# A change to a kernel

A Trainium2 kernel in raw Bass. Each change is traced through the code before it is run; then its result is given, and at the end why.

## The inputs

The reference program's inputs, by name, type and shape:

~~~text
L0_attn_a_u: float32 [16, 256, 128]
L0_attn_a_A_log: float32 [64]
L0_attn_a_D: float32 [128]
L0_attn_a_C_re: float32 [128, 64]
L0_attn_a_C_im: float32 [128, 64]
L0_attn_a_log_dt: float32 [128]
L0_attn_b_W_attn: float32 [768, 128]
L0_attn_b_W_proj: float32 [128, 512]
L0_ffn_Wg: float32 [128, 8]
L0_ffn_bg: float32 [8]
L0_ffn_W1: float32 [8, 128, 256]
L0_ffn_b1: float32 [8, 256]
L0_ffn_W2: float32 [8, 256, 128]
L0_ffn_b2: float32 [8, 128]
~~~

## The kernel

This version passes the check below. Parts that the changes do not touch are left out, as marked.

~~~python
import math
from contextlib import ExitStack
from dataclasses import dataclass
import numpy as np
import concourse.bass as bass
from concourse import mybir
F32 = mybir.dt.float32
F16 = mybir.dt.float16
U32 = mybir.dt.uint32
I32 = mybir.dt.int32
ALU = mybir.AluOpType
ACT = mybir.ActivationFunctionType
AX_X = mybir.AxisListType.X
P = 128
BATCH, SEQ, D = 16, 256, 128
HALVES = SEQ // P
TILES = BATCH * HALVES
# ... lines 18 to 20 left out
HEADS, SETS = 16, 4
HD = D // HEADS
# ... lines 23 to 25 left out
CONV_BATCHES = 4
CONV_CHUNKS = BATCH // CONV_BATCHES
CONV_TILES = CONV_BATCHES * HALVES
FFN_TILES = 4
FFN_CHUNKS = TILES // FFN_TILES
CH = FFN_TILES * P
QUADS, LANES = 4, 4
SLOT = 32
SCALE = 1.0 / math.sqrt(HD)
PAIRS = SETS // 2
TILE = 3 * BANK
BOTH = None
STEPS_Q = (((0, 0, 0), (1, 0, 0), (2, 1, BOTH)),
           ((2, 0, 0), (3, 0, 0), (0, 1, BOTH)),
           ((1, 1, BOTH), (3, 1, BOTH), (0, 0, 1)),
           ((1, 0, 1), (2, 0, 1), (3, 0, 1)))
# ... lines 42 to 48 stand in the diff
WSCALE = 64.0
W_MIN, W_MAX, B1_MAX = 2.0 ** -3, 2.0 ** 7, 2.0 ** 13
PRODUCTS = ((0, 0), (0, 1), (1, 0))
HRING = 4
LAG = 2
ERING = 8
ROWS = 2 * LANES * HD
def dft_constants():
    n = np.arange(SEQ)
    f = np.arange(SEQ)
    ang = 2.0 * np.pi * np.outer(f, n) / FREQ
    cos, sin = np.cos(ang), -np.sin(ang)
    nyq = np.cos(np.pi * n)
    sin_packed = sin.copy()
    sin_packed[0] = nyq
    forward = np.concatenate([cos, sin_packed])
# ... lines 65 to 90 left out
def build_in(nc, dr, out, ctx):
    def sb(name, shape, dt=F32, of=ctx):
        return of.enter_context(nc.sbuf_tensor(name, shape, dt))
    def sem(name):
        return ctx.enter_context(nc.semaphore(name))
    psum = ctx.enter_context(nc.psum_tensor("psum", [P, 8 * BANK], F32))
    def bank(n):
        return psum[:, n * BANK:(n + 1) * BANK]
    stream = sb("stream", [P, TILES, D])
    mixed = sb("mixed", [P, TILES, D])
# ... lines 101 to 115 left out
    in_bounds = sb("in_bounds", [P, P])
# ... lines 117 to 125 left out
    wproj = sb("wproj", [P, SETS, D])
# ... lines 127 to 144 left out
        spread = sb("spread", [P, ERING, P], of=own)
        ktap = sb("ktap", [P, HALVES, D], of=own)
        khat = sb("khat", [P, 5, D], of=own)
        prod = sb("prod", [P, 2, 4, BANK], of=own)
        yhat = sb("yhat", [P, 2, 4, BANK], of=own)
    with ExitStack() as own:
        at_x = sb("at_x", [P, 2, 2, SEQ], F16, of=own)
        parts = sb("parts", [P, 2, 2, SETS + 2, SEQ], F16, of=own)
        qstack = sb("qstack", [P, 2, QUADS, SETS, SEQ], F16, of=own)
        kstack = sb("kstack", [P, 2, QUADS, SEQ], F16, of=own)
        vstack = sb("vstack", [P, 2, HALVES, 2 * HD + HEADS * SLOT], of=own)
        with ExitStack() as inner:
            sb("prob_first_steps", [P, 2, TILE], of=inner)
            hidden_first = sb("hidden_first", [P, HRING, HBLK, CH], of=inner)
            hidden_parts_first = sb("hidden_parts_first", [P, HRING, 2, HBLK, CH], F16, of=inner)
# ... lines 160 to 166 stand in the diff
        hidden_parts_second = sb("hidden_parts_second", [P, HRING, 2, HBLK, CH], F16, of=own)
    with ExitStack() as own:
        hidden_whole = sb("hidden_whole", [P, HRING, HBLK, CH], of=own)
        gen_w1 = sb("gen_w1", [P, EXPERTS, HIDDEN], of=own)
        gen_w2 = sb("gen_w2", [P, EXPERTS * HBLK, D], of=own)
    with ExitStack() as own:
        gen_xt = sb("gen_xt", [P, SEQ], of=own)
        gen_qk = sb("gen_qk", [P, SETS + 1, SEQ], of=own)
        gen_v = sb("gen_v", [P, HALVES, D], of=own)
        q_h, k_h = sb("gen_q_head", [HD, SETS, SEQ], of=own), sb("gen_k_head", [HD, SEQ], of=own)
        v_h = sb("gen_v_head", [P, HALVES, HD], of=own)
        gen_masked = sb("gen_masked", [P, HALVES, SEQ], of=own)
        raw = sb("gen_scores", [P, SETS, HALVES, SEQ], of=own)
        peak, shift = sb("gen_peak", [P, SETS * HALVES], of=own), sb("gen_shift", [P, SETS * HALVES], of=own)
        weights = sb("gen_weights", [P, SETS * HALVES, SEQ], of=own)
        total, inv_total = sb("gen_total", [P, SETS * HALVES], of=own), sb("gen_inverse", [P, SETS * HALVES], of=own)
        turned_w = sb("gen_turned", [P, SETS, 4 * P], of=own)
        o_h = sb("gen_out", [P, SETS * HALVES, HD], of=own)
# ... lines 185 to 187 left out
    scratch = nc.dram_tensor("qk_parts", [2, ROWS, QUADS, SETS + 2, SEQ], F16, kind="Internal").ap()
    dq = nc.dram_tensor("gen_q", [BH, SETS, HD, SEQ], F32, kind="Internal").ap()
    dk = nc.dram_tensor("gen_k", [BH, HD, SEQ], F32, kind="Internal").ap()
    dv = nc.dram_tensor("gen_v_rows", [BH, SEQ, HD], F32, kind="Internal").ap()
    do = nc.dram_tensor("gen_o", [BH, SETS, SEQ, HD], F32, kind="Internal").ap()
# ... lines 193 to 211 left out
    conv_norm, expert_norm, mixed_norm = new_norm("conv"), new_norm("expert"), new_norm("mixed")
# ... lines 213 to 219 left out
    xt_up, xt_copied, xt_high, xt_low, logit_up, routed, gap_exp = (sem(n) for n in (
        "xt_up", "xt_copied", "xt_high", "xt_low", "logits_up", "routed", "gap_exp"))
# ... lines 222 to 225 left out
    STACK = 2 * 2 * LANES * 16
    ranged, range_up, counted, count_up, judged = (sem(n) for n in (
        "weight_ranged", "weight_range_up", "counted", "count_up", "judged"))
    zeroed, at_up, at_high, at_low, qkv_up, hi_done, lo_done, v_up, v_copied = (sem(n) for n in (
        "v_zeroed", "at_x_up", "at_x_high", "at_x_low", "qkv_up", "qk_high", "qk_low", "v_up", "v_copied"))
# ... lines 231 to 234 left out
    turned, inverted_den, o_normed, rows_up, in_count, projected, attn_done = (sem(n) for n in (
        "out_turned", "den_inverted", "out_normed", "rows_turned", "range_counted", "projected", "attn_done"))
# ... lines 237 to 251 left out
    first = Experts(0, False, stream, mixed, hidden_first, hidden_parts_first, w1, w2)
    second = Experts(FFN_CHUNKS, False, stream, mixed, hidden_second, hidden_parts_second, w1, w2)
    gen_first = Experts(2 * FFN_CHUNKS, True, stream, mixed, hidden_whole, None, gen_w1, gen_w2)
    gen_second = Experts(3 * FFN_CHUNKS, True, stream, mixed, hidden_whole, None, gen_w1, gen_w2)
    def vector_norm_stats(e, norm, i, x, t0, n):
        for t in range(t0, t0 + n):
            last = e.bn_stats(stats[:, t, :], x[:, t, :])
        last.then_inc(norm.stats, 1)
        e.wait_ge(norm.stats, i + 1)
        for t in range(t0, t0 + n):
            last = e.bn_aggr(meanvar[:, t, :], stats[:, t, :])
        last.then_inc(norm.agg, 1)
    def gpsimd_norm_rstd(e, norm, i, t0, n):
        e.wait_ge(norm.agg, i + 1)
        e.tensor_scalar(vareps[:, t0:t0 + n], meanvar[:, t0:t0 + n, 1], EPS, None, ALU.add).then_inc(norm.eps, 1)
# ... lines 267 to 278 stand in the diff
    def vector_conv_normed(e, ch):
        vector_norm_out(e, conv_norm, ch, stream, ch * CONV_TILES, CONV_TILES)
    def gpsimd_conv_rstd(e, ch):
        gpsimd_norm_rstd(e, conv_norm, ch, ch * CONV_TILES, CONV_TILES)
    def sync_loads(e):
        def load_x(i):
            tiles = slice(i * CONV_TILES, (i + 1) * CONV_TILES)
            e.dma_start(stream[:, tiles, :], x_tiles[:, tiles, :]).then_inc(s_x[i], 16)
        e.dma_start(a_log[:], dr["L0_attn_a_A_log"].rearrange("(a n) -> a n", a=1).to_broadcast([P, STATES]))\
         .then_inc(s_small, 16)
        e.dma_start(log_dt[:], dr["L0_attn_a_log_dt"].rearrange("(p a) -> p a", a=1)).then_inc(s_small, 16)
        e.dma_start(ramp[:], dr["c_ramp"]).then_inc(s_small, 16)
        e.dma_start(c_re[:], dr["L0_attn_a_C_re"]).then_inc(s_small, 16)
        e.dma_start(eye[:], dr["c_eye"]).then_inc(s_small, 16)
        e.dma_start(skip_d[:], dr["L0_attn_a_D"].rearrange("(p a) -> p a", a=1)).then_inc(s_small, 16)
# ... lines 294 to 303 left out
        e.dma_start(bg[:], dr["L0_ffn_bg"].rearrange("(a n) -> a n", a=1).to_broadcast([P, EXPERTS]))\
# ... lines 305 to 309 left out
        e.dma_start(wproj[:], dr["w_proj_rows"]).then_inc(s_attw, 16)
    def sync_keep(e):
        for ch in range(CONV_CHUNKS):
            tiles = slice(ch * CONV_TILES, (ch + 1) * CONV_TILES)
            e.wait_ge(conv_out, HALVES * (ch + 1))
            e.dma_start(kept_x[:, tiles], stream[:, tiles]).then_inc(s_kept, 16)
# ... lines 316 to 334 left out
    def vector_taps(e):
        e.wait_ge(dt_ready, 1)
        e.tensor_scalar(z[:], neg_a[:], dt[:, 0:1], -1.0, ALU.mult, ALU.mult).then_inc(z_ready, 1)
        e.wait_ge(s_small, SMALL)
        for n in range(STATES):
# ... lines 340 to 346 left out
            if n % 2:
                j = n // 2
                e.wait_ge(decayed, n + 1)
                if j < 2:
                    e.tensor_scalar(chain[:, j, :], decay[:, r, :], c_re[:, n:n + 1], None, ALU.mult)\
                     .then_inc(chained, 1)
                else:
                    e.wait_ge(chained, j - 1)
                    e.scalar_tensor_tensor(out=chain[:, j % 2, :], in0=decay[:, r, :], scalar=c_re[:, n:n + 1],
                                           in1=chain[:, j % 2, :], op0=ALU.mult, op1=ALU.add).then_inc(chained, 1)
            else:
                if n >= ERING:
                    e.wait_ge(tapped, (n - ERING) // 2 + 1)
                e.tensor_scalar(spread[:, r, :], eye[:], c_re[:, n:n + 1], None, ALU.mult).then_inc(spread_up, 1)
        e.wait_ge(chained, STATES // 2)
        e.tensor_tensor(chain[:, 0, 0:1], chain[:, 0, 0:1], skip_d[:], ALU.add).then_inc(skip_added, 1)
# ... lines 363 to 387 left out
    qkv_flat = mixed[:, TILES - (SETS + 2):TILES, :].rearrange("p t m -> p (t m)")
# ... lines 389 to 400 left out
    def gpsimd_low_weights(e, n):
        for i, (flat, (high, low)) in enumerate(CUTS):
            share = flat.shape[1] // CONV_CHUNKS
            cols = slice(n * share, (n + 1) * share)
# ... lines 405 to 420 left out
    def vector_products(e, ch):
        for f in range(2):
# ... lines 423 to 427 left out
            for n, (src, k) in enumerate(((re, f), (im, 2 + f), (re, 2 + f), (im, last_cos))):
                e.tensor_tensor(prod[:, f, n, :].rearrange("p (b m) -> p b m", m=D),
                                src.rearrange("p (b m) -> p b m", m=D),
                                khat[:, k:k + 1, :].to_broadcast([P, CONV_BATCHES, D]), ALU.mult)\
                 .then_inc(multiplied, 1)
    def gpsimd_combine(e, ch):
# ... lines 434 to 436 left out
        for f in range(2):
# ... lines 438 to 440 left out
            e.tensor_tensor(yhat[:, s, 2 + f, :], prod[:, f, 2, :], prod[:, f, 3, :], ALU.add).then_inc(combined, 1)
    def tensor_inverse(e, ch):
        e.wait_ge(combined, 4 * (ch + 1))
        for h in range(HALVES):
            if ch:
                e.wait_ge(conv_out, HALVES * (ch - 1) + h + 1)
            for i in range(4):
                last = e.matmul(bank(4 + h), inverse[:, i, h * P:(h + 1) * P], yhat[:, ch % 2, i, :], start=(i == 0),
                                stop=(i == 3))
            last.then_inc(inverted, 1)
    def vector_residual(e, ch):
        for h in range(HALVES):
            e.wait_ge(inverted, HALVES * ch + h + 1)
            half = stream[:, ch * CONV_TILES:(ch + 1) * CONV_TILES, :].rearrange("p (b h) m -> p h b m", h=HALVES)[:, h]
            e.tensor_tensor(half, bank(4 + h).rearrange("p (b m) -> p b m", m=D), half, ALU.add).then_inc(conv_out, 1)
    def bias_bank(m, ch):
# ... lines 457 to 463 stand in the diff
    def vector_route_normed(e, m, ch):
# ... lines 465 to 470 stand in the diff
        if n:
            e.wait_ge(combt_copied, n)
        for i in range(FFN_TILES):
            last = e.transpose(bank(6)[:, i * P:(i + 1) * P], normed[:, ch * FFN_TILES + i, :], eye[:])
        last.then_inc(xt_up, 1)
    def scalar_xt(e, m, ch):
        n, s = m.at + ch, ch % 2
        e.wait_ge(xt_up, n + 1)
        if n >= 2:
            e.wait_ge(hid_up, HBLK * EXPERTS * (n - 1))
        e.copy(xt[:, s, :], bank(6)).then_inc(xt_copied, 1)
        if not m.whole:
            e.copy(xt_parts[:, s, 0, :], bank(6)).then_inc(xt_high, 1)
    def gpsimd_xt_low(e, m, ch):
        s = ch % 2
        e.wait_ge(xt_high, m.at + ch + 1)
        e.tensor_tensor(xt_parts[:, s, 1, :], xt[:, s, :], xt_parts[:, s, 0, :], ALU.subtract).then_inc(xt_low, 1)
    def tensor_logits(e, m, ch):
        n, s = m.at + ch, ch % 2
        e.wait_ge(xt_copied, n + 1)
        if m is second and ch == 0:
# ... lines 492 to 498 left out
    def vector_top(e, m, ch):
        n, s = m.at + ch, ch % 2
        e.wait_ge(logit_up, n + 1)
        e.tensor_tensor(logits[:, s], bias_bank(m, ch)[:, 0:FFN_TILES * EXPERTS].rearrange("p (t e) -> p t e", e=EXPERTS),
                        bg[:].rearrange("p (a e) -> p a e", a=1).to_broadcast([P, FFN_TILES, EXPERTS]), ALU.add)\
# ... lines 504 to 517 left out
    def vector_combine(e, m, ch):
        n, s = m.at + ch, ch % 2
        at = STEPS * n
# ... lines 521 to 523 left out
        e.tensor_scalar(wpair[:, s, 1, :], gap[:, s, :], 1.0, None, ALU.add).then_inc(routed, 1)
        e.wait_ge(routed, at + 6)
        e.reciprocal(wpair[:, s, 0, :], wpair[:, s, 1, :]).then_inc(routed, 1)
        e.wait_ge(routed, at + 7)
        e.tensor_tensor(wpair[:, s, 1, :], wpair[:, s, 0, :], gap[:, s, :], ALU.mult).then_inc(routed, 1)
        for k in range(2):
            last = e.tensor_tensor(pick[:, s, k], expert_no[:],
                                   top_no[:, s, :, k:k + 1].to_broadcast([P, FFN_TILES, EXPERTS]), ALU.is_equal)
        last.then_inc(routed, 1)
        e.wait_ge(routed, at + 9)
        for k in range(2):
            last = e.tensor_tensor(pick[:, s, k], pick[:, s, k],
                                   wpair[:, s, k, :].rearrange("p (t a) -> p t a", a=1).to_broadcast(
                                       [P, FFN_TILES, EXPERTS]), ALU.mult)
# ... lines 538 to 541 left out
        e.tensor_tensor(comb[:, s], pick[:, s, 0], pick[:, s, 1], ALU.add).then_inc(routed, 1)
        e.wait_ge(routed, at + 11)
        e.tensor_scalar(comb_y[:, s], comb[:, s], 1.0 if m.whole else 1.0 / WSCALE, None, ALU.mult).then_inc(routed, 1)
# ... lines 545 to 567 left out
    def vector_base(e, m, ch):
        n, t0 = m.at + ch, ch * FFN_TILES
        e.wait_ge(base_up, n + 1)
        e.wait_ge(routed, STEPS * n + 12)
        e.tensor_tensor(m.y[:, t0:t0 + FFN_TILES, :], bias_bank(m, ch).rearrange("p (t m) -> p t m", m=D),
                        m.x[:, t0:t0 + FFN_TILES, :], ALU.add).then_inc(based, 1)
    def tensor_up(e, m, ch, ex):
# ... lines 575 to 578 left out
        for k in range(HBLK):
# ... lines 580 to 582 left out
            cols = slice(k * P, (k + 1) * P)
# ... lines 584 to 634 left out
    def vector_accumulate(e, m, ch, ex):
        s, i, t0 = ch % 2, (m.at + ch) * EXPERTS + ex, ch * FFN_TILES
        e.wait_ge(down_up, i + 1)
        if ex == 0:
            e.wait_ge(based, m.at + ch + 1)
        else:
            e.wait_ge(accum, i)
        for t in range(FFN_TILES):
            last = e.scalar_tensor_tensor(out=m.y[:, t0 + t, :], in0=bank(4 + i % 2)[:, t * P:(t + 1) * P],
                                          scalar=comb_y[:, s, t, ex:ex + 1], in1=m.y[:, t0 + t, :], op0=ALU.mult,
                                          op1=ALU.add)
        last.then_inc(accum, 1)
    def lagging(ch, ex):
        i = ch * EXPERTS + ex - LAG
        return divmod(i, EXPERTS) if i >= 0 else None
    TAIL = [divmod(FFN_CHUNKS * EXPERTS - LAG + i, EXPERTS) for i in range(LAG)]
    def vector_mixed_stats(e, ch):
        e.wait_ge(accum, EXPERTS * (ch + 1))
        vector_norm_stats(e, mixed_norm, ch, mixed, ch * FFN_TILES, FFN_TILES)
# ... lines 654 to 659 stand in the diff
    def vector_range(e, step):
        if step < EXPERTS:
            for n, part in enumerate((w1[:, 0, step, :],
                                      w2[:, 0, HBLK * step:HBLK * (step + 1), :].rearrange("p k d -> p (k d)"))):
                at = n * EXPERTS + step
                last = e.tensor_reduce(widest[:, at:at + 1], part, AX_X, ALU.max, apply_absolute_value=True)
            last.then_inc(ranged, 1)
        elif step == EXPERTS:
            e.wait_ge(ranged, EXPERTS)
            e.reduce_max(extent[:, 0:2], widest[:].rearrange("p (n e) -> p n e", n=2), AX_X)
            for at, part in ((2, wqkv_parts[:, 0].rearrange("p g d -> p (g d)")), (3, b1[:])):
                last = e.tensor_reduce(extent[:, at:at + 1], part, AX_X, ALU.max, apply_absolute_value=True)
            last.then_inc(ranged, 1)
        elif step == EXPERTS + 1:
            e.wait_ge(range_up, 1)
            e.reduce_max(extents[:], bank(7)[0:1, 0:4 * P].rearrange("a (n p) -> a n p", p=P), AX_X).then_inc(ranged, 1)
        elif step == EXPERTS + 2:
            e.wait_ge(ranged, EXPERTS + 2)
            e.tensor_scalar(within[:, 0:3], extents[:, 0:3], W_MIN * WSCALE, None, ALU.is_ge).then_inc(ranged, 1)
            e.wait_ge(ranged, EXPERTS + 3)
            e.scalar_tensor_tensor(out=within[:, 0:3], in0=extents[:, 0:3], scalar=W_MAX * WSCALE, in1=within[:, 0:3],
                                   op0=ALU.is_le, op1=ALU.mult)
            e.tensor_scalar(within[:, 3:4], extents[:, 3:4], B1_MAX, None, ALU.is_le).then_inc(ranged, 1)
# ... lines 683 to 694 left out
    def tensor_at_x(e, b):
        e.wait_ge(mixed_norm.out, HALVES * b // FFN_TILES + 1)
        if b == 0:
            e.wait_ge(based, FFN_CHUNKS - 1)
        elif b == 2:
            e.wait_ge(lo_done, 6)
        else:
            e.wait_ge(v_copied, max(1, b - 1))
        for h in range(HALVES):
            last = e.transpose(bank(at_bank(b))[:, h * P:(h + 1) * P], normed[:, HALVES * b + h, :], eye[:])
        last.then_inc(at_up, 1)
    def scalar_at_x_high(e, b):
        e.wait_ge(at_up, b + 1)
        e.copy(at_x[:, b % 2, 0, :], bank(at_bank(b))[:, 0:SEQ]).then_inc(at_high, 1)
    def vector_at_x_high(e, b):
        e.wait_ge(at_up, b + 1)
        e.wait_ge(v_up, b - 1)
        e.tensor_copy(at_x[:, b % 2, 0, :], bank(at_bank(b))[:, 0:SEQ]).then_inc(at_high, 1)
    def vector_at_x_low(e, b):
        e.wait_ge(at_high, b + 1)
        e.tensor_tensor(at_x[:, b % 2, 1, :], bank(at_bank(b))[:, 0:SEQ], at_x[:, b % 2, 0, :], ALU.subtract)\
         .then_inc(at_low, 1)
    def qkv_bank(b, j):
        return (6, 7, 6)[j] if b == 0 else 6
    def qkv_sets(j):
        return range(2 * j, min(2 * j + 2, SETS + 1))
    def tensor_qk(e, b, j):
        e.wait_ge(at_low, b + 1)
        if b == 0 and j == 0:
            e.wait_ge(xt_high, FFN_CHUNKS)
        elif b == 0 and j == 1:
# ... lines 726 to 733 stand in the diff
        for n, g in enumerate(qkv_sets(j)):
            for i, (w_part, x_part) in enumerate(PRODUCTS):
                last = e.matmul(to[:, n * SEQ:(n + 1) * SEQ], wqkv_parts[:, w_part, g, :], at_x[:, b % 2, x_part, :],
                                start=(i == 0), stop=(i == len(PRODUCTS) - 1))
        last.then_inc(qkv_up, 1)
    def qk_places(b, j, part):
        if j < 2:
            return parts[:, b % 2, part, 2 * j:2 * j + 2, :]
        blocks = parts[:, b % 2].rearrange("p h g t -> p (h g) t")
        at = (KEYS, SETS + 2 + SWAPPED) if part == 0 else (SWAPPED, SETS + 2 + KEYS)
        return blocks[:, at[0]:at[1] + 1:at[1] - at[0], :]
    def qk_source(b, j):
        if j < 2:
            return bank(qkv_bank(b, j)).rearrange("p (g t) -> p g t", t=SEQ)
        return bank(qkv_bank(b, j))[:, 0:SEQ].rearrange("p (a t) -> p a t", a=1).to_broadcast([P, 2, SEQ])
# ... lines 749 to 751 left out
    def vector_qk_high(e, b, j):
# ... lines 753 to 755 left out
        e.tensor_scalar(qk_places(b, j, 0), qk_source(b, j), 1.0 / WSCALE, None, ALU.mult).then_inc(hi_done, 1)
    def vector_qk_low(e, b, j):
        e.wait_ge(hi_done, 3 * b + j + 1)
        high = qk_places(b, j, 0) if j < 2 else parts[:, b % 2, 0, KEYS:KEYS + 1, :].to_broadcast([P, 2, SEQ])
        e.scalar_tensor_tensor(out=qk_places(b, j, 1), in0=qk_source(b, j), scalar=1.0 / WSCALE, in1=high, op0=ALU.mult,
                               op1=ALU.subtract).then_inc(lo_done, 1)
    def sync_stack(e, b):
        s = b % 2
        e.wait_ge(lo_done, 3 * (b + 1))
        if b >= 2:
            e.wait_ge(s_stack[s], STACK * (b // 2))
        for c in range(QUADS):
            e.dma_start(scratch[s].rearrange("(p h) c g t -> p h c (g t)", h=2)[:, :, c],
                        parts[c * SLOT:(c + 1) * SLOT, s].rearrange("p h g t -> p h (g t)")).then_inc(s_parts[s], 16)
        e.wait_ge(s_parts[s], 64 * (b // 2 + 1))
        if b >= 2:
            e.wait_ge(scored, STEPS_B * (b - 1))
        for lane in range(LANES):
            rows = scratch[s, 2 * HD * lane:2 * HD * (lane + 1)]
            for twice in range(2):
                at = slice(SLOT * lane + 2 * HD * twice, SLOT * lane + 2 * HD * (twice + 1))
                e.dma_start(qstack[at, s].rearrange("p c g t -> p c (g t)"),
                            rows[:, :, 0:SETS, :].rearrange("p c g t -> p c (g t)")).then_inc(s_stack[s], 16)
                e.dma_start(kstack[at, s], rows[:, :, KEYS + twice, :]).then_inc(s_stack[s], 16)
    def tensor_v(e, b):
        s = b % 2
        if b == 0:
            e.wait_ge(combt_copied, FFN_CHUNKS)
# ... lines 784 to 790 stand in the diff
                                wqkv_parts[:, w_part, SETS + 1, :], start=(i == 0), stop=(i == len(PRODUCTS) - 1))
        last.then_inc(v_up, 1)
    def v_places(b):
        return vstack[:, b % 2, :, 2 * HD:].rearrange("p h (n r) -> p h n r", r=SLOT)[:, :, :, 0:HD]
    def v_source():
        return bank(6)[:, 0:HALVES * D].rearrange("p (h n d) -> p h n d", n=HEADS, d=HD)
    def scalar_v_first(e):
        e.wait_ge(v_up, 1)
        e.wait_ge(zeroed, 3)
        e.mul(v_places(0), v_source(), 1.0 / WSCALE).then_inc(v_copied, 1)
    def vector_v(e, b):
        e.wait_ge(v_up, b + 1)
        if b >= 2:
            e.wait_ge(weighed, STEPS_B * (b - 1))
        e.tensor_scalar(v_places(b), v_source(), 1.0 / WSCALE, None, ALU.mult).then_inc(v_copied, 1)
    def step_of(n):
        return n // STEPS_B, n // 4 % QUADS, n % 4
    def tensor_scores(e, n):
# ... lines 809 to 818 left out
        for i, (lane, keys, pair) in enumerate(STEPS_Q[t]):
            at = slice(SLOT * lane, SLOT * (lane + 1))
# ... lines 821 to 834 left out
    def gpsimd_mask(e, n):
# ... lines 836 to 838 left out
        if t < 2:
            e.affine_select(blocks[:, 0:3:2], blocks[:, 0:3:2], [[0, 2], [0, 2], [1, P]], ALU.is_ge, 0.0, base=0,
                            channel_multiplier=-1)
            e.affine_select(blocks[:, 4:6], blocks[:, 4:6], [[0, 2], [0, 2], [1, P]], ALU.is_ge, 0.0, base=0,
                            channel_multiplier=-1).then_inc(masked, 1)
        elif t == 2:
            e.affine_select(blocks[:, 0:5], blocks[:, 0:5], [[0, 5], [0, 2], [1, P]], ALU.is_ge, 0.0, base=0,
                            channel_multiplier=-1).then_inc(masked, 1)
        else:
            e.affine_select(blocks[:, 0:5:2], blocks[:, 0:5:2], [[0, 3], [0, 2], [1, P]], ALU.is_ge, 0.0, base=0,
# ... lines 849 to 854 left out
    def tensor_weigh(e, n):
        b, c, t = step_of(n)
        keys, pair, needs = SUMS_Q[t]
        if n % STEPS_B == 0:
            e.wait_ge(v_copied, b + 1)
        if n == 0:
            e.wait_ge(based, FFN_CHUNKS)
        elif t == 0:
            e.wait_ge(turned, n // 4)
        e.wait_ge(masked, n - t + needs + 1)
        to = bank(7) if keys == 0 else bank(7)[:, SEQ:2 * SEQ]
        for lane in range(LANES):
            first = SLOT * (c * LANES + lane) + 2 * HD * (1 - pair)
            last = e.matmul(to[SLOT * lane:SLOT * (lane + 1)], vstack[:, b % 2, keys, first:first + SLOT],
                            weights_of(n - t, lane, keys, pair), start=(t == 0), stop=(t == 3))
        last.then_inc(weighed, 1)
    def vector_turn(e, t):
        b, c, _ = step_of(4 * t)
        r = t % 2
        e.wait_ge(weighed, 4 * (t + 1))
# ... lines 875 to 926 stand in the diff
    def vector_count(e):
        e.wait_ge(count_up, 1)
        e.reduce_sum(good[0:1, 0:1], bank(6)[0:1, 0:P], AX_X).then_inc(counted, 1)
    def tensor_count(e):
        e.wait_ge(combt_copied, 2 * FFN_CHUNKS)
        e.wait_ge(counted, 1)
        e.transpose(bank(6)[0:1, 0:P], good[:, 1:2], eye[:]).then_inc(count_up, 1)
    def vector_judge(e):
        e.wait_ge(counted, 2)
        e.tensor_scalar(bad_scores[:], good[0:1, 0:1], float(P * P) - 0.5, None, ALU.is_lt)\
         .then_inc(judged, 1)
        e.wait_ge(ranged, EXPERTS + 6)
        e.wait_ge(judged, 1)
        e.tensor_tensor(bad[:], bad_scores[:], bad_weights[:], ALU.max).then_inc(judged, 1)
    def vector_conv(e):
# ... lines 942 to 944 left out
        for ch in range(CONV_CHUNKS):
# ... lines 946 to 950 left out
            if ch == 2:
                vector_route_normed(e, first, 0)
# ... lines 953 to 964 left out
        for ch in range(CONV_CHUNKS):
# ... lines 966 to 974 left out
        for ch in range(CONV_CHUNKS):
# ... lines 976 to 1013 left out
    def vector_ahead(e, ch, ex):
        if (ch, ex) == (0, 0):
            vector_route_stats(e, first, 1)
        elif (ch, ex) == (0, 1):
            vector_route_normed(e, first, 1)
        elif ex == 4 and ch + 2 < FFN_CHUNKS:
            vector_route_stats(e, first, ch + 2)
        elif ex == 6 and ch + 2 < FFN_CHUNKS:
            vector_route_normed(e, first, ch + 2)
# ... lines 1023 to 1027 left out
    def tensor_first(e):
        e.wait_ge(low_cut, CONV_CHUNKS)
        e.wait_ge(s_attw, ATTW)
        for ch in range(FFN_CHUNKS):
            for ex in range(EXPERTS):
# ... lines 1033 to 1039 left out
                if ch + 1 < FFN_CHUNKS:
                    if (ch + 1, ex) == (FFN_CHUNKS - 1, 2):
                        e.wait_ge(at_low, 1)
                    if (ch + 1, ex) == (FFN_CHUNKS - 1, 5):
                        e.wait_ge(lo_done, 3)
                    if (ch + 1, ex) == (FFN_CHUNKS - 1, 6):
                        e.wait_ge(lo_done, 2)
# ... lines 1047 to 1066 left out
        for ch in range(FFN_CHUNKS):
# ... lines 1068 to 1085 left out
    def vector_first(e):
# ... lines 1087 to 1089 left out
        for ch in range(FFN_CHUNKS):
            for ex in range(EXPERTS):
# ... lines 1092 to 1099 left out
                if ch in (1, 2):
                    if ex == 1:
                        vector_mixed_stats(e, ch - 1)
                    elif ex == 5:
                        vector_mixed_normed(e, ch - 1)
# ... lines 1105 to 1116 left out
    def gpsimd_first(e):
# ... lines 1118 to 1120 left out
        ones = vstack[:, :, :, 2 * HD:].rearrange("p s h (n r) -> p s h n r", r=SLOT)
        e.memset(ones[:, :, :, :, HD:HD + 1], 1.0).then_inc(zeroed, 1)
        e.memset(in_bounds[:], 1.0).then_inc(zeroed, 1)
        for ch in range(FFN_CHUNKS):
# ... lines 1125 to 1127 left out
                if ch + 1 < FFN_CHUNKS:
                    gpsimd_route(e, first, ch + 1, routing_step(ch + 1, ex))
                if ch in (1, 2) and ex == 2:
                    gpsimd_mixed_rstd(e, ch - 1)
    def tensor_second(e):
        tensor_weigh(e, LAST - 4)
        tensor_weigh(e, LAST - 3)
        e.wait_ge(exped, LAST)
        tensor_up(e, second, 0, 0)
        tensor_weigh(e, LAST - 2)
        tensor_up(e, second, 0, 1)
        tensor_weigh(e, LAST - 1)
        for ch in range(FFN_CHUNKS):
            for ex in range(EXPERTS):
                if ch or ex >= 2:
                    tensor_up(e, second, ch, ex)
# ... lines 1144 to 1155 stand in the diff
                    tensor_count(e)
        for due in TAIL:
            tensor_down(e, second, *due)
    def scalar_second(e):
        e.wait_ge(scored, LAST)
        for ch in range(FFN_CHUNKS):
            for ex in range(EXPERTS):
                scalar_relu(e, second, ch, ex)
                if ch + 1 < FFN_CHUNKS:
                    scalar_route(e, second, ch + 1, routing_step(ch + 1, ex))
    def vector_second(e):
        for ch in range(FFN_CHUNKS):
            for ex in range(EXPERTS):
                vector_low(e, second, ch, ex)
                if (ch, ex) == (0, 0):
                    vector_turn(e, LAST // 4 - 1)
                    vector_rows(e, BATCH - 1)
# ... lines 1173 to 1179 stand in the diff
                    vector_route_stats(e, second, FFN_CHUNKS - 1)
                if (ch, ex) == (1, 7):
                    vector_route_normed(e, second, FFN_CHUNKS - 1)
                if ch == FFN_CHUNKS - 1:
                    if ex == 0:
                        vector_count_rows(e)
                    elif ex == 2:
                        vector_range(e, EXPERTS + 1)
                        vector_count(e)
                    elif ex == 3:
                        vector_range(e, EXPERTS + 2)
                    elif ex == 4:
                        vector_judge(e)
        for due in TAIL:
            vector_accumulate(e, second, *due)
    def gpsimd_second(e):
        for ch in range(FFN_CHUNKS):
            for ex in range(EXPERTS):
                gpsimd_low(e, second, ch, ex)
                if (ch, ex) == (1, 5):
                    gpsimd_route_rstd(e, second, FFN_CHUNKS - 1)
                if ch + 1 < FFN_CHUNKS:
                    gpsimd_route(e, second, ch + 1, routing_step(ch + 1, ex))
    def sync_store(e, m, ch, stored_of):
        t0 = ch * FFN_TILES
        e.wait_ge(accum, EXPERTS * (m.at + ch + 1))
        e.dma_start(out_tiles[:, t0:t0 + FFN_TILES, :], mixed[:, t0:t0 + FFN_TILES, :]).then_inc(stored_of, 16)
    LAST = BATCH * STEPS_B
    STARTS = [divmod(n, STEPS_B) for n in range(LAST)]
    def tensor_beside(e, b, at):
        if b + 2 < BATCH and at == 0:
# ... lines 1211 to 1218 stand in the diff
            if at == 0:
                e.wait_ge(v_copied, BATCH)
                tensor_xt(e, second, 0)
            elif at == 4:
# ... lines 1223 to 1238 stand in the diff
                e.wait_ge(down_up, EXPERTS * FFN_CHUNKS)
            scalar_exp(e, n)
            if n == LAST - STEPS_B:
                scalar_xt(e, second, 0)
            elif n == LAST - STEPS_B + 5:
                scalar_gap(e, second, 0)
            elif n == LAST - STEPS_B + 8:
                scalar_comb_t(e, second, 0)
    def vector_beside(e, b, at):
        if b + 2 < BATCH and at == 0:
            vector_at_x_high(e, b + 2)
            vector_at_x_low(e, b + 2)
        if b + 2 < BATCH and at in (4, 8, 12):
            vector_qk_high(e, b + 2, at // 4 - 1)
# ... lines 1253 to 1272 stand in the diff
            vector_range(e, EXPERTS)
        if b + 1 == BATCH:
            if at == 4:
                vector_top(e, second, 0)
            elif at == 6:
                vector_combine(e, second, 0)
            elif at == 14:
# ... lines 1280 to 1286 stand in the diff
        for n in range(LAST):
            b, at = STARTS[n]
            if at == 3 and b % 2 == 0 and b // 2 + 2 < FFN_CHUNKS:
                gpsimd_mixed_rstd(e, b // 2 + 2)
            if at == 3 and b % 2 and b >= 3:
                gpsimd_route_rstd(e, second, (b - 3) // 2)
            if n == LAST - STEPS_B + 3:
                gpsimd_xt_low(e, second, 0)
            gpsimd_mask(e, n)
    MAIN = 2 * FFN_CHUNKS * EXPERTS
    GEN = 3 * FFN_CHUNKS * EXPERTS
    WROTE = 16 * (SETS + 1 + HALVES)
    def tensor_general_experts(e, m, weights_landed):
        e.wait_ge(g_weights, weights_landed)
        for ch in range(FFN_CHUNKS):
# ... lines 1302 to 1309 left out
        for ch in range(FFN_CHUNKS):
# ... lines 1311 to 1315 left out
    def vector_general_experts(e, m):
        for ch in range(FFN_CHUNKS):
            vector_route_stats(e, m, ch)
            vector_route_normed(e, m, ch)
# ... lines 1320 to 1324 left out
            if m is gen_first:
                e.wait_ge(accum, EXPERTS * (m.at + ch + 1))
                vector_norm_stats(e, mixed_norm, FFN_CHUNKS + ch, mixed, ch * FFN_TILES, FFN_TILES)
                vector_norm_out(e, mixed_norm, FFN_CHUNKS + ch, mixed, ch * FFN_TILES, FFN_TILES)
    def gpsimd_general_experts(e, m):
        for ch in range(FFN_CHUNKS):
            gpsimd_route_rstd(e, m, ch)
            if m is gen_first:
                gpsimd_norm_rstd(e, mixed_norm, FFN_CHUNKS + ch, ch * FFN_TILES, FFN_TILES)
    def sync_general(e):
        e.dma_start(stream[:], kept_x).then_inc(g_stream, 16)
# ... lines 1336 to 1338 left out
        e.wait_ge(mixed_norm.out, 2 * FFN_CHUNKS)
        e.dma_start(gen_masked[:], dr["c_masked"]).then_inc(g_dma, 16)
        for b in range(BATCH):
            heads = slice(b * HEADS, (b + 1) * HEADS)
            e.wait_ge(g_act, 2 * (b + 1))
            for g in range(SETS):
                e.dma_start(dq[heads, g], gen_qk[:, g, :]).then_inc(g_dma, 16)
            e.dma_start(dk[heads], gen_qk[:, SETS, :]).then_inc(g_dma, 16)
            for h in range(HALVES):
                e.dma_start(dv[heads, h * P:(h + 1) * P, :].rearrange("n t d -> t n d"),
                            gen_v[:, h, :].rearrange("t (n d) -> t n d", d=HD)).then_inc(g_dma, 16)
# ... lines 1350 to 1363 left out
        for t in range(TILES):
# ... lines 1365 to 1367 left out
            for n in range(HEADS):
                e.dma_start(
                    gen_tok[:].rearrange("p (g l c d) -> p g l c d", g=SETS, l=LANES, d=HD)[:, :, n % LANES, n // LANES, :],
# ... lines 1371 to 1374 left out
        for ch in range(FFN_CHUNKS):
            sync_store(e, gen_second, ch, s_stored)
        e.wait_ge(s_stored, 2 * 16 * FFN_CHUNKS)
    def tensor_general(e):
        tensor_general_experts(e, gen_first, 32)
        e.wait_ge(accum, GEN)
        e.wait_ge(mixed_norm.out, 2 * FFN_CHUNKS)
# ... lines 1382 to 1396 left out
        with e.Fori(0, BH) as i:
# ... lines 1398 to 1411 left out
            for g in range(SETS):
                for h in range(HALVES):
                    for k in range(HALVES):
                        at = (k * HALVES + h) * P
                        last = e.matmul(psum[:, (g * HALVES + h) * HD:(g * HALVES + h + 1) * HD],
# ... lines 1417 to 1419 left out
        for t in range(TILES):
# ... lines 1421 to 1425 left out
            for g in range(SETS):
                last = e.matmul(psum[:, BANK:BANK + D], gen_rows[:, g * P:(g + 1) * P], wproj[:, g, :], start=(g == 0),
# ... lines 1428 to 1459 left out
    def vector_general(e):
# ... lines 1461 to 1463 left out
        with e.Fori(0, BH) as i:
            e.wait_ge(l_p, i * PEN + 1)
            for g in range(SETS):
                last = e.tensor_tensor(raw[:, g], psum[:, g * BANK:g * BANK + HALVES * SEQ].rearrange(
                    "p (h k) -> p h k", k=SEQ), gen_masked[:], ALU.add)
# ... lines 1469 to 1472 left out
            e.tensor_scalar(shift[:], peak[:], -SCALE, None, ALU.mult).then_inc(l_v, 1)
            e.wait_ge(l_a, i * AN + 1)
            e.reciprocal(inv_total[:], total[:]).then_inc(l_t, 1)
            e.wait_ge(l_t, i + 1)
            e.tensor_tensor(weights[:], weights[:], inv_total[:].rearrange("p (n a) -> p n a", a=1).to_broadcast(
                [P, SETS * HALVES, SEQ]), ALU.mult).then_inc(l_v, 1)
            e.wait_ge(l_p, i * PEN + 3)
            e.tensor_copy(o_h[:], psum[:, 0:SETS * HALVES * HD].rearrange("p (n d) -> p n d", d=HD)).then_inc(l_v, 1)
        for t in range(TILES):
            e.wait_ge(g_pe, 2 * BATCH + 2 * t + 2)
            e.tensor_tensor(stream[:, t, :], psum[:, BANK:BANK + D], mixed[:, t, :], ALU.add).then_inc(g_dve, 1)
# ... lines 1484 to 1494 left out
    def sync_program(e):
# ... lines 1496 to 1499 left out
        for ch in range(FFN_CHUNKS):
            sync_store(e, second, ch, s_stored)
# ... lines 1502 to 1540 left out
def kernel(**inputs):
# ... lines 1542 to 1546 left out
    arrays["w_proj_rows"] = np.ascontiguousarray(
        np.asarray(inputs["L0_attn_b_W_proj"]).T.reshape(SETS, QUADS, LANES, HD, D).transpose(2, 1, 3, 0, 4)
# ... lines 1549 to 1558 left out
~~~

## The check

Each version is built for the chip and then run in the instruction-level simulator with its race detector on. The run must end, and the outputs must be finite and agree with the reference within bounds. A version can fail by a data race, a semaphore race, a deadlock, NaN or inf, wrong values, a read of memory that it has not written, or a refusal by the build. The simulator fills memory that was never written with NaN and refuses most reads of bytes that still belong to an earlier tile.

## Change 1, to the kernel above

~~~diff
--- before.py
+++ after.py
@@ -42,7 +42,6 @@
 SUMS_Q = ((0, 0, 1), (1, 0, 2), (1, 1, 2), (0, 1, 3))
 STEPS_B = 4 * QUADS
 PROBS = 7
-WEIGH_LAG = 4
 KEYS, SWAPPED = SETS, SETS + 1
 RDEN_MIN, RDEN_MAX = 1e-15, 1e25
 MASKED = -1e38
@@ -160,7 +159,7 @@
         prob = sb("prob", [P, PROBS, TILE], of=own)
         o_tok = sb("o_tok", [P, 2, BANK], of=own)
         o_norm = sb("o_norm", [P, PAIRS, 2 * 2 * LANES, SLOT], of=own)
-        rden = sb("rden", [P, QUADS, 2 * 2 * LANES, 2], of=own)
+        rden = sb("rden", [P, 2, QUADS, 2 * 2 * LANES, 2], of=own)
         o_rows = sb("o_rows", [P, PAIRS, HALVES, 2, P], of=own)
     with ExitStack() as own:
         hidden_second = sb("hidden_second", [P, HRING, HBLK, CH], of=own)
@@ -267,12 +266,14 @@
         e.wait_ge(norm.eps, i + 1)
         e.tensor_tensor(rstd[:, t0:t0 + n], vareps[:, t0:t0 + n], minus_half[:, t0:t0 + n], ALU.pow)\
          .then_inc(norm.rstd, 1)
-    def vector_norm_out(e, norm, i, x, t0, n):
+    def vector_norm_tiles(e, norm, i, x, t0, n):
         e.wait_ge(norm.rstd, i + 1)
         for t in range(t0, t0 + n):
             last = e.tensor_scalar(normed[:, t, :], x[:, t, :], meanvar[:, t, 0:1], rstd[:, t:t + 1],
                                    ALU.subtract, ALU.mult)
-        last.then_inc(norm.out, 1)
+        return last
+    def vector_norm_out(e, norm, i, x, t0, n):
+        vector_norm_tiles(e, norm, i, x, t0, n).then_inc(norm.out, 1)
     def vector_conv_stats(e, ch):
         e.wait_ge(s_x[ch], 16)
         vector_norm_stats(e, conv_norm, ch, stream, ch * CONV_TILES, CONV_TILES)
@@ -457,7 +458,7 @@
         return bank(6) if m is second and ch == 0 else bank(7)
     def vector_route_stats(e, m, ch):
         if m is second:
-            e.wait_ge(attn_done, FFN_TILES // HALVES * (ch + 1))
+            e.wait_ge(attn_done, FFN_TILES * (ch + 1))
         vector_norm_stats(e, expert_norm, m.at + ch, m.x, ch * FFN_TILES, FFN_TILES)
     def gpsimd_route_rstd(e, m, ch):
         gpsimd_norm_rstd(e, expert_norm, m.at + ch, ch * FFN_TILES, FFN_TILES)
@@ -465,6 +466,13 @@
         if m is second:
             e.wait_ge(at_up, FFN_TILES // HALVES * (ch + 1))
         vector_norm_out(e, expert_norm, m.at + ch, m.x, ch * FFN_TILES, FFN_TILES)
+    def vector_second_normed_half(e, ch, half):
+        t0 = ch * FFN_TILES
+        if half == 0:
+            e.wait_ge(at_up, FFN_TILES // HALVES * (ch + 1))
+            vector_norm_tiles(e, expert_norm, second.at + ch, second.x, t0, FFN_TILES // 2)
+        else:
+            vector_norm_out(e, expert_norm, second.at + ch, second.x, t0 + FFN_TILES // 2, FFN_TILES // 2)
     def tensor_xt(e, m, ch):
         n = m.at + ch
         e.wait_ge(expert_norm.out, n + 1)
@@ -654,6 +662,13 @@
     def vector_mixed_normed(e, ch):
         e.wait_ge(xt_up, ch + 1)
         vector_norm_out(e, mixed_norm, ch, mixed, ch * FFN_TILES, FFN_TILES)
+    def vector_mixed_normed_half(e, ch, half):
+        t0 = ch * FFN_TILES
+        if half == 0:
+            e.wait_ge(xt_up, ch + 1)
+            vector_norm_tiles(e, mixed_norm, ch, mixed, t0, FFN_TILES // 2)
+        else:
+            vector_norm_out(e, mixed_norm, ch, mixed, t0 + FFN_TILES // 2, FFN_TILES // 2)
     def gpsimd_mixed_rstd(e, ch):
         gpsimd_norm_rstd(e, mixed_norm, ch, ch * FFN_TILES, FFN_TILES)
     RANGE_STEPS = EXPERTS + 3
@@ -726,8 +741,8 @@
             e.wait_ge(routed, STEPS * (FFN_CHUNKS - 1) + 1)
         elif b == 0:
             e.wait_ge(lo_done, 1)
-        elif j == 2 and b >= 3:
-            e.wait_ge(attn_done, b - 2)
+        elif j and b >= 3:
+            e.wait_ge(attn_done, HALVES * (b - 3) + j)
         elif j:
             e.wait_ge(lo_done, 3 * b + j)
         to = bank(qkv_bank(b, j))
@@ -784,7 +799,7 @@
         elif b + 1 < BATCH:
             e.wait_ge(lo_done, 3 * (b + 2))
         else:
-            e.wait_ge(attn_done, BATCH - 2)
+            e.wait_ge(attn_done, HALVES * (BATCH - 2))
         for h in range(HALVES):
             for i, (w_part, x_part) in enumerate(PRODUCTS):
                 last = e.matmul(bank(6)[:, h * P:(h + 1) * P], at_x[:, s, x_part, h * P:(h + 1) * P],
@@ -875,52 +890,56 @@
         e.transpose(o_tok[:, r, :], bank(7)).then_inc(turned, 1)
         heads = o_tok[:, r, :].rearrange("p (n i r) -> p n i r", i=PAIRS, r=2 * HD)
         e.wait_ge(turned, t + 1)
-        e.reciprocal(rden[:, c], heads[:, :, :, HD]).then_inc(inverted_den, 1)
+        e.reciprocal(rden[:, b % 2, c], heads[:, :, :, HD]).then_inc(inverted_den, 1)
         e.wait_ge(inverted_den, t + 1)
         e.tensor_tensor(o_norm[:, :, :, HD * c:HD * (c + 1)].rearrange("p i n d -> p n i d"),
                         heads[:, :, :, 0:HD],
-                        rden[:, c].rearrange("p n (i a) -> p n i a", a=1).to_broadcast([P, 2 * 2 * LANES, PAIRS, HD]),
+                        rden[:, b % 2, c].rearrange("p n (i a) -> p n i a", a=1).to_broadcast(
+                            [P, 2 * 2 * LANES, PAIRS, HD]),
                         ALU.mult).then_inc(o_normed, 1)
     def vector_rows(e, b):
         e.wait_ge(o_normed, QUADS * (b + 1))
         if b:
-            e.wait_ge(projected, b)
+            e.wait_ge(projected, HALVES * b)
         e.transpose(o_rows[:].rearrange("p a h k t -> p (a h k t)"), o_norm[:].rearrange("p a n r -> p (a n r)"))\
          .then_inc(rows_up, 1)
-        rd = rden[:].rearrange("p g n i -> p (g n i)")
-        if b == 0:
+    def vector_bounds(e, b, upper):
+        rd = rden[:, b % 2].rearrange("p g n i -> p (g n i)")
+        if b == 0 and not upper:
             e.wait_ge(zeroed, 3)
         else:
-            e.wait_ge(in_count, 2 * b)
-        e.scalar_tensor_tensor(out=in_bounds[:], in0=rd, scalar=RDEN_MIN, in1=in_bounds[:], op0=ALU.is_ge, op1=ALU.mult)\
-         .then_inc(in_count, 1)
-        e.wait_ge(in_count, 2 * b + 1)
-        e.scalar_tensor_tensor(out=in_bounds[:], in0=rd, scalar=RDEN_MAX, in1=in_bounds[:], op0=ALU.is_le, op1=ALU.mult)\
-         .then_inc(in_count, 1)
+            e.wait_ge(in_count, 2 * b + upper)
+        if upper:
+            e.scalar_tensor_tensor(out=in_bounds[:], in0=rd, scalar=RDEN_MAX, in1=in_bounds[:], op0=ALU.is_le,
+                                   op1=ALU.mult).then_inc(in_count, 1)
+        else:
+            e.scalar_tensor_tensor(out=in_bounds[:], in0=rd, scalar=RDEN_MIN, in1=in_bounds[:], op0=ALU.is_ge,
+                                   op1=ALU.mult).then_inc(in_count, 1)
     def project_bank(b):
         return bank(6) if b + 1 < BATCH else bank(7)
-    def tensor_project(e, b):
+    def tensor_project(e, b, h):
         e.wait_ge(rows_up, b + 1)
         if b + 3 < BATCH:
-            e.wait_ge(lo_done, 3 * (b + 3) + 2)
+            e.wait_ge(lo_done, 3 * (b + 3) + h + 1)
+        elif b + 3 == BATCH and h == 0:
+            e.wait_ge(v_copied, BATCH - 1)
         elif b + 3 == BATCH:
-            e.wait_ge(v_copied, BATCH - 1)
+            e.wait_ge(attn_done, HALVES * b + 1)
         elif b + 2 == BATCH:
             e.wait_ge(combt_copied, FFN_CHUNKS + 1)
         else:
             e.wait_ge(turned, BATCH * QUADS)
-        for h in range(HALVES):
-            for g in range(SETS):
-                last = e.matmul(project_bank(b)[:, h * P:(h + 1) * P], o_rows[:, g // 2, h, g % 2, :], wproj[:, g, :],
-                                start=(g == 0), stop=(g == SETS - 1))
+        for g in range(SETS):
+            last = e.matmul(project_bank(b)[:, h * P:(h + 1) * P], o_rows[:, g // 2, h, g % 2, :], wproj[:, g, :],
+                            start=(g == 0), stop=(g == SETS - 1))
         last.then_inc(projected, 1)
-    def vector_attended(e, b):
-        tiles = slice(HALVES * b, HALVES * (b + 1))
-        e.wait_ge(projected, b + 1)
+    def vector_attended(e, b, h):
+        tile = HALVES * b + h
+        e.wait_ge(projected, tile + 1 if b + 2 < BATCH else HALVES * (b + 1))
         if b == 0:
             e.wait_ge(s_kept, 16 * CONV_CHUNKS)
-        e.tensor_tensor(stream[:, tiles, :], project_bank(b)[:, 0:SEQ].rearrange("p (h m) -> p h m", h=HALVES),
-                        mixed[:, tiles, :], ALU.add).then_inc(attn_done, 1)
+        e.tensor_tensor(stream[:, tile, :], project_bank(b)[:, h * P:(h + 1) * P], mixed[:, tile, :], ALU.add)\
+         .then_inc(attn_done, 1)
     def vector_count_rows(e):
         e.wait_ge(in_count, 2 * BATCH)
         e.reduce_sum(good[:, 1:2], in_bounds[:], AX_X).then_inc(counted, 1)
@@ -1144,12 +1163,13 @@
                 if due := lagging(ch, ex):
                     tensor_down(e, second, *due)
                 if (ch, ex) == (0, 2):
-                    tensor_project(e, BATCH - 1)
+                    tensor_project(e, BATCH - 1, 0)
+                    tensor_project(e, BATCH - 1, 1)
                 if ch + 1 < FFN_CHUNKS:
                     if (ch + 1, ex) == (1, 2):
                         e.wait_ge(based, FFN_CHUNKS + 1)
                     if (ch + 1, ex) == (1, 3):
-                        e.wait_ge(attn_done, BATCH)
+                        e.wait_ge(attn_done, HALVES * BATCH)
                     tensor_route(e, second, ch + 1, routing_step(ch + 1, ex))
                 if (ch, ex) == (FFN_CHUNKS - 1, 1):
                     tensor_range(e)
@@ -1173,7 +1193,12 @@
                 if due := lagging(ch, ex):
                     vector_accumulate(e, second, *due)
                 if (ch, ex) == (0, 2):
-                    vector_attended(e, BATCH - 1)
+                    vector_attended(e, BATCH - 1, 0)
+                    vector_attended(e, BATCH - 1, 1)
+                if (ch, ex) in ((0, 3), (0, 4)):
+                    vector_bounds(e, BATCH - 2, ex - 3)
+                if (ch, ex) in ((0, 5), (0, 6)):
+                    vector_bounds(e, BATCH - 1, ex - 5)
                 if ch + 1 < FFN_CHUNKS:
                     vector_route(e, second, ch + 1, routing_step(ch + 1, ex))
                 if (ch, ex) == (1, 4):
@@ -1211,8 +1236,8 @@
             tensor_at_x(e, b + 2)
         if b + 2 < BATCH and at in (4, 8, 12):
             tensor_qk(e, b + 2, at // 4 - 1)
-        if b and at == 10:
-            tensor_project(e, b - 1)
+        if 0 < b < BATCH - 1 and at in (7, 11):
+            tensor_project(e, b - 1, at // 8)
         if b + 1 < BATCH and at == 14:
             tensor_v(e, b + 1)
         if b + 1 == BATCH:
@@ -1223,16 +1248,20 @@
                 tensor_logits(e, second, 0)
             elif at == 8:
                 tensor_comb_t(e, second, 0)
+            elif at in (10, 11):
+                tensor_project(e, b - 1, at - 10)
             elif at == 14:
-                e.wait_ge(attn_done, BATCH - 1)
+                e.wait_ge(attn_done, HALVES * (BATCH - 1))
                 tensor_base(e, second, 0)
     def tensor_attention(e):
         for n in range(LAST):
             if n:
                 tensor_scores(e, n)
             tensor_beside(e, *STARTS[n])
-            if n >= WEIGH_LAG:
-                tensor_weigh(e, n - WEIGH_LAG)
+            if n >= 4:
+                at = n - n % 4 - 4
+                for i in ((), (0,), (1, 2), (3,))[n % 4]:
+                    tensor_weigh(e, at + i)
     def scalar_attention(e):
         for n in range(LAST):
             if n == 2:
@@ -1253,20 +1282,24 @@
             vector_qk_low(e, b + 2, at // 4 - 1)
         if b and at == 5:
             vector_rows(e, b - 1)
-        if b and at == 10:
-            vector_attended(e, b - 1)
+        if b >= 2 and at in (2, 6):
+            vector_bounds(e, b - 2, at // 4)
+        if 0 < b < BATCH - 1 and at in (6, 10):
+            vector_attended(e, b - 1, at // 8)
+        if b + 1 == BATCH and at in (9, 10):
+            vector_attended(e, b - 1, at - 9)
         if b + 1 < BATCH and at == 14:
             vector_v(e, b + 1)
         if b % 2 == 0 and b // 2 + 2 < FFN_CHUNKS:
             if at == 1:
                 vector_mixed_stats(e, b // 2 + 2)
-            elif at == 6:
-                vector_mixed_normed(e, b // 2 + 2)
+            elif at in (9, 13):
+                vector_mixed_normed_half(e, b // 2 + 2, at // 12)
         if b % 2 and b >= 3:
             if at == 1:
                 vector_route_stats(e, second, (b - 3) // 2)
-            elif at == 6:
-                vector_route_normed(e, second, (b - 3) // 2)
+            elif at in (9, 13):
+                vector_second_normed_half(e, (b - 3) // 2, at // 12)
         if b == 12 and at % 2:
             vector_range(e, at // 2)
         if b == 14 and at == 1:
@@ -1280,7 +1313,7 @@
                 vector_base(e, second, 0)
     def vector_attention(e):
         for n in range(LAST):
-            if n % 4 == 3 and n >= WEIGH_LAG + 3:
+            if n % 4 == 3 and n >= 4:
                 vector_turn(e, n // 4 - 1)
             vector_beside(e, *STARTS[n])
     def gpsimd_attention(e):
~~~

### Trace

1. Hunks in order.
 - `WEIGH_LAG` is removed.
 - `rden` gains a leading dimension of 2, 512 to 1024 bytes per partition.
 - `vector_norm_out` is split, with a helper `vector_norm_tiles`.
 - `vector_route_stats` counts `attn_done` per tile. Half versions are added for the second and mixed normalisations (`normed`, `expert_norm.out`, `mixed_norm.out`).
 - `tensor_qk` waits on `attn_done` for j = 1 and 2. `tensor_v(15)` waits for 28.
 - `vector_turn` writes `rden[:, b % 2, c]`. `vector_bounds` leaves `vector_rows` (`in_count`, `in_bounds`).
 - `tensor_project` and `vector_attended` become one half each (banks 6 and 7, `projected`, `attn_done`).
 - The second phase places both halves and the last bounds.
 - `tensor_beside`, `tensor_attention` and `vector_beside` get new positions; `vector_attention` only drops `WEIGH_LAG`, and its turns stay where they were.

2. `rden` shapes. `heads[:, :, :, HD]` is [P,16,2], equal to `rden[:, b % 2, c]`. `rden[:, b % 2]` flattens to 4·16·2 = 128 columns, the width of `in_bounds`. Everything is SBUF on VectorE. Growth is 512 bytes, and `o_rows` shifts by the same; the total cannot be formed.

3. Is a `rden` slot rewritten before its bounds are taken? Turn t runs at n = 4(t+1)+3, so batch b's first turn (t = 4b) is at local step 7 of batch b and its last at local step 3 of batch b+1. `vector_bounds(b - 2, ...)` runs at local steps 2 and 6 of batch b. For b = 2 the reads of slot 0 are at n = 34 and 38; the next write to slot 0 is turn 8 at n = 39. The turn at n = 35 writes slot 1. All are on one VectorE, and before the reciprocal writes `rden` the turn passes `e.wait_ge(turned, t + 1)` on its own transpose, a later compute instruction than the bounds, so their reads are complete. The producer's completion was awaited by `e.wait_ge(inverted_den, t + 1)` on the same engine. Closed.

4. `in_count` chain. Calls are bounds 0..13 in batches 2..15, then bounds 14 at (0,3),(0,4) and 15 at (0,5),(0,6). The waits run zeroed, 1, 2, 3, ..., 31, and `vector_count_rows` at the last chunk waits for 32. Turn 63 is at (0,0), before bounds 15. No call is missing.

5. The late bounds read `rden` during the second phase, where `hidden_second` reuses the region's start. Offsets from the start: `at_x` 2048, `parts` to 14336, `qstack` to 30720, `kstack` to 34816, `vstack` to 43264, `prob` to 86272, `o_tok` to 90368, `o_norm` to 94464, then `rden`. The hidden pair takes 16384·HBLK bytes, so six blocks would be needed to reach `rden` if BANK is 512. HBLK's line is left out, but `tensor_up(e, second, 0, 0)` is already issued before `tensor_weigh(e, LAST - 1)` reads `vstack`, which points to a small HBLK. No printed line shows an overlap.

6. New weighing order. For n = 5: weigh 0; n = 6: 1, 2; n = 7: 3; n = 8: none. At n = 255, `at` is 248 and weigh 251 runs. `tensor_second` starts at LAST − 4 = 252. Every index occurs once, in order. Weigh 4 at n = 9 waits `turned` 1, from turn 0 at vector n = 7, which waits `weighed` 4, issued at tensor n = 7. No cycle.

7. Can the delayed weighs starve the seven probability slots? Step 7 reuses tile 0's slot. By `STEPS_Q`, tile 0 holds lane 2, keys 1, both pairs, last used by weigh 2, issued at tensor step 6. Tile 1 also ends at weigh 2; tiles 2 and 3 end at weigh 3, issued at step 7, for reuse at 9 and 10. Tile 4, reused at 11, ends at weigh 6, issued at 10. The exact waits in `scalar_exp` and `tensor_scores` are left out. Even a coarse wait such as `weighed >= n − 3` would make exp(8) wait for weigh 4, behind scores(9), which with two score slots needs only exp(7). No cycle appears.

8. Bank 6 in a middle batch, b = 5. Step 4: qk(7,0). Step 7: project(4,0) waits `lo_done` 22, the low part of qk(7,0). Vector step 6 waits `projected` 9, then sets `attn_done` 9. Step 8: qk(7,1) waits 2·4+1 = 9. Step 11: project(4,1) waits `lo_done` 23. Vector step 10 waits `projected` 10 and sets `attn_done` 10. Step 12: qk(7,2) waits 10. Step 14: v(6) waits `lo_done` 24. Each PE write to the bank follows the last VectorE read, so the collision the Trainium skill describes in "PSUM — Partial Sum Buffer" is excluded, disjoint columns included.

9. Vector step 6 waits for tensor step 7, a forward wait. Tensor step 7 needs `rows_up` (vector 5), `lo_done` (vector 4) and scores; the step-5 weigh needs the turn from vector 3. Vector step 10 waits for tensor 11, whose step-9 weigh needs the turn at vector 7 and whose project needs low j = 1 at vector 8. Both resolve.

10. First trip: batch 0 has no project, and qk(2,j) waits `lo_done` 6+j for j = 1 and 2. Batch 1: project(0,0) waits 10, and qk(3,1) waits `attn_done` 1. Good.

11. Last trips. Batch 14: project(13,0) waits `v_copied` 15, from v(14) in batch 13. Project(13,1) waits `attn_done` 27, from attended(13,0), so the PE does not write half 1 while half 0 is read. v(15) at step 14 waits 28. Batch 15: projects 14 at steps 10 and 11 wait `combt_copied` 9; the vector at 9 waits `projected` 30, met by tensor step 11, which needs nothing from vector 9. The step-9 weigh uses the turn at vector 7. `tensor_base` waits 30. Batch 15's own projects use bank 7 after `turned` 64; both adds wait 32.

12. `o_rows` reuse: `vector_rows(e, b)` waits `projected` 2b, both halves of every earlier batch. `o_norm` is read at step 5 and next written by the turn at 7 on the same engine, behind its `e.wait_ge(turned, t + 1)`, whose transpose comes after that read. Closed.

13. `attn_done` counts for statistics: b = 3, chunk 0 waits 4, both halves of batches 0 and 1, finished in batch 2. b = 15, chunk 6 waits 28, finished in batch 14. Chunk 7 waits 32 after (0,2).

14. Halved normalisation. Even b: chunk b//2+2 at steps 9 and 13. For b = 0 chunk 2 finishes at step 13, and `tensor_at_x(4)` at batch 2 waits `mixed_norm.out` 3. The first half carries no increment, but the later half on the same in-order VectorE does. The WAR waits, `xt_up` and `at_up`, stand before half 0 and cover all four tiles. `meanvar` and `rstd` are indexed by tile, and no other statistics for those tiles fall between 1 and 13. For odd b, `expert_norm.out` for second chunk 0 is raised in batch 3, long before `tensor_xt` in batch 15. Closed.

15. Do `vector_v` and the `vstack` reuse survive the later weighs? `vector_v(b+1)` at batch b step 14 waits `weighed` 16b; weigh 16b−1 is issued at n = 16b+3. Closed.

16. Nothing fails on the printed lines. The riskiest access is project(b−1,1) and attended(b−1,0) sharing bank 6. It closes by `e.wait_ge(attn_done, HALVES * (b - 3) + j)` in `tensor_qk`, and in batch 14 by `e.wait_ge(attn_done, HALVES * b + 1)`. What remains is a left-out wait on `projected`, `attn_done` or `weighed` with an old count. The forecast is a pass.

Verdict before the run: it passes the check (chance of passing: 87 in 100).

### Result

The version passed the check. It also gave the right result on a Trainium2 chip.

## Why change 1 passed

A near version failed with a data race:

~~~text
PsumBankConflict: PSUM bank conflict (core 0): PE WRITE(psum) and the earlier DVE READ(psum) both use PSUM bank 6, partitions 0-31, and nothing orders them: the earlier instruction is DVE instruction #1391 and engine PE is only synchronized with DVE instructions through #1388.
Prior Instruction I-7837 : DVE TensorTensor wait:S[projected]>=29 out=[dt.float32@stream_set+3584:[[4096, 128], [1, 128]]] in=[dt.float32@psum_set+3072:[[4096, 128], [1, 128]], dt.float32@mixed_set+3584:[[4096, 128], [1, 128]]] op=AluOpType.add  update:S[attn_done]++1
[cut]
~~~

From that version to this one:

~~~diff
--- before.py
+++ after.py
@@ -922,6 +922,8 @@
         if b + 3 < BATCH:
             e.wait_ge(lo_done, 3 * (b + 3) + h + 1)
+        elif b + 3 == BATCH and h == 0:
+            e.wait_ge(v_copied, BATCH - 1)
         elif b + 3 == BATCH:
-            e.wait_ge(v_copied, BATCH - 1)
+            e.wait_ge(attn_done, HALVES * b + 1)
         elif b + 2 == BATCH:
             e.wait_ge(combt_copied, FFN_CHUNKS + 1)
@@ -934,5 +936,5 @@
     def vector_attended(e, b, h):
         tile = HALVES * b + h
-        e.wait_ge(projected, tile + 1)
+        e.wait_ge(projected, tile + 1 if b + 2 < BATCH else HALVES * (b + 1))
         if b == 0:
             e.wait_ge(s_kept, 16 * CONV_CHUNKS)
~~~

The easiest place to break is batch 14's projection. Both halves go to bank 6, and `tensor_project(e, 14, h)` waits only for `rows_up` 15 and `combt_copied` 9 in both cases. Nothing on PE therefore holds half 1 behind the read of half 0. The guard is on the reader: `HALVES * (b + 1)` makes both adds of batch 14 wait for `projected` 30, so both writes are complete before either read.

In the near version the add waited for `projected>=29`. The message names that add: stream offset 3584 is tile 28, and PSUM offset 3072 is bank 6. The PE write it met is then most likely `tensor_project(e, 14, 1)`, whose line is cut. PE was synchronised through DVE #1388. That fits the transpose of the turn at step 7, followed by its reciprocal, its multiply, and the add as #1391.

The deciding rule is bank by quadrant, not columns. It is in the message and in the Trainium skill's "PSUM — Partial Sum Buffer".

In the middle batches `e.wait_ge(attn_done, HALVES * (b - 3) + j)` on PE precedes half 1. Batch 13 has `attn_done` 27. The kernel before the change read both halves in one add after both were projected.

The trace in hindsight. The forecast was right. Step 11 decided it: "the vector at 9 waits `projected` 30, met by tensor step 11". It also counted `attn_done` 27 for project(13,1), and step 8 closed the middle batches. Step 16 quotes the lines for the middle batches and for the projection of batch 13, which runs in batch 14, but not the `projected` 30 wait, which is what the near run shows to be needed. Step 5's small HBLK and step 7's exp and score-slot waits rested on left-out lines. The pass settles both for this simulator run, and the correct chip result is consistent with it.

To carry over. When a projection and its PSUM read are split into halves that share a bank, check for every batch, the last ones included, that the second half's write is ordered with the first half's read, either by a PE wait on the read or by a reader wait for both writes.
